# A change to a kernel

A Trainium2 kernel in Tile for eight cores. Each change is traced through the code before it is run; then its result is given, and at the end why.

## The inputs

From the reference program:

~~~python
kernel_name = 'mk_recurrent_d1_jaxref_r4_c70a21'
~~~

The reference program's inputs, by name, type and shape, before any split over the cores:

~~~text
L0_attn_x: bfloat16 [4, 1024, 256]
L0_attn_W_q: bfloat16 [256, 256]
L0_attn_W_k: bfloat16 [256, 256]
L0_attn_W_v: bfloat16 [256, 256]
L0_attn_W_o: bfloat16 [256, 256]
L0_ffn_wqkv: bfloat16 [2, 256, 1536]
L0_ffn_q_scale: bfloat16 [2, 64]
L0_ffn_k_scale: bfloat16 [2, 64]
L0_ffn_wo: bfloat16 [2, 512, 256]
L0_ffn_ln_g: bfloat16 [2, 256]
L0_ffn_ln_b: bfloat16 [2, 256]
L0_ffn_w1: bfloat16 [2, 256, 1364]
L0_ffn_b1: bfloat16 [2, 1364]
L0_ffn_w2: bfloat16 [2, 682, 256]
L0_ffn_b2: bfloat16 [2, 256]
~~~

## The kernel

This version passes the check below. Parts that the changes do not touch are left out, as marked.

~~~python
import contextlib
import ml_dtypes
import numpy as np
from concourse import bass, mybir
from concourse.kernels.custom_comms.operand import DstId, remote_transfer
from concourse.kernels.custom_comms.subchip_allgather import plan
from concourse.libnrt import TRN2_NUM_CORES_PER_NODE, PhysicalAddress, get_dma_mask_from_physical, logical_to_physical_core_id
BF = mybir.dt.bfloat16
F32 = mybir.dt.float32
AF = mybir.ActivationFunctionType
ALU = mybir.AluOpType
ENG = mybir.EngineType
GROUPS = [list(range(8))]
HID = 682
LN_EPS = 1e-5
DH = 64
SEGS = [[(1, 0, 2, 0), (3, 2, 2, 256)], [(0, 0, 1, 0), (2, 1, 2, 128), (4, 3, 1, 384)]]
def input_shard_spec():
    return {
        "L0_attn_x": (("core_a", "core_b"), None, None),
        "L0_attn_W_q": ("hbm", None),
        "L0_attn_W_k": ("hbm", None),
        "L0_attn_W_v": ("hbm", None),
    }
def _tables():
    half = np.arange(0, DH, 2, dtype=np.float64)
    inv = 1.0 / 10000.0 ** (half / DH)
    t = np.arange(-128, 512, dtype=np.float64)
    fr = t[:, None] * inv[None, :]
    base = (half + 0.4 * DH) / (1.4 * DH)
    sc = base[None, :] ** ((t[:, None] - 192.0) / 64.0)
    cos, sin = np.cos(fr), np.sin(fr)
    cols = [(cos * sc).T[:, 128:], (sin * sc).T[:, 128:], (cos / sc).T, (sin / sc).T]
    return np.concatenate(cols, 1).astype(ml_dtypes.bfloat16)
def _consts():
    out = np.zeros((128, 512), np.float32)
    p = np.arange(128)
    out[:, 0:128] = np.eye(128)
    out[:, 128:256] = np.eye(128) - 1.0 / 256.0
    out[:, 256:384] = np.where(p[None, :] > p[:, None], -1e30, 0.0)
    out[:, 384:512] = p[:, None] // 32 == p[None, :] // 32
    return out.astype(ml_dtypes.bfloat16)
def gather(tc, every, fin, blocks):
    NODE = TRN2_NUM_CORES_PER_NODE
    same = plan(2, 0) == plan(2, 1)
    with tc.collective(replica_groups=GROUPS, shared_outs=[every[:]], sems=4, alternate_barrier_sems=True) as cc:
        for b in blocks:
            for arm in tc.SwitchCoreId([ENG.Pool], n=NODE if same else 4 * NODE):
                node = arm.node_id_4 & 1
                first = arm.logical % NODE // 8 * 8
# ... lines 51 to 53 left out
                masks = [get_dma_mask_from_physical(c, cores[0]) for c in cores]
                cc.remote_dma_fused([remote_transfer(dst_ids=[DstId(rid=pa.rid, pnc=pa.pnc)], dma_engine_mask=masks[me], remote_sem=cc.sems[b].sem, src=fin[:, b, :], dst=every[:, b, me, :])])
                for n in range(4) if b == 3 and me == 0 else ():
                    cc.wait_inc(cc.sems[n], sum(m.bit_count() for m in masks), acquire=[every[:, n]])
def chunk(c):
    return (c * 128, 128 if c < 5 else 42)
def kernel(tc, ins, outs):
    nc = tc.nc
    sel_np = np.zeros((8, 128, 2), np.float32)
    sel_np[1::2, :, 0] = 1.0
    consts = (nc.inline_tensor(sel_np.reshape(8 * 128, 2), name="sel_tab"), nc.inline_tensor(_tables(), name="rot_tab"), nc.inline_tensor(_consts(), name="cst_tab"))
    pids = (nc.vector.partition_id(), nc.sync.partition_id())
    with tc.tile_pool(name="chk", bufs=1) as chk:
        unsafe = program(tc, ins, outs, consts, pids, chk)
        with tc.If(unsafe != 0):
            program(tc, ins, outs, consts, pids, None)
def program(tc, ins, outs, consts, pids, chk):
# ... lines 71 to 73 left out
    mmul = nc.tensor.matmul
    sel_d, tab_d, cst_d = consts
    pid_v, pid_s = pids
    exact = chk is None
    if not exact:
        rcs = chk.tile([128, 128], F32, name="rcs")
        rok = chk.tile([128, 128], F32, name="rok")
        cnt = chk.tile([128, 1], F32, name="cnt")
        cntb = chk.tile([128, 1], BF, name="cntb")
        cnts = chk.tile([128, 8, 1], BF, name="cnts")
        bad = chk.tile([1, 8], F32, name="bad")
        badi = chk.tile([1, 1], mybir.dt.int32, name="badi")
    with contextlib.ExitStack() as ctx:
        E = ctx.enter_context
        cst = E(tc.tile_pool(name="cst", bufs=1))
        wk = E(tc.tile_pool(name="wk", bufs=2))
        psS = E(tc.psum_pool(name="psS", bufs=3))
        psA = E(tc.psum_pool(name="psA", bufs=1))
        psM = E(tc.psum_pool(name="psM", bufs=1))
        E(tc.manual_schedule(engines={ENG.Activation, ENG.DVE, ENG.PE, ENG.Pool}))
        def mm():
            return psM.tile([128, 512], F32, name="mm", tag="mm")
        def mmb():
            return psM.tile([128, 1024], BF, name="mmb", tag="mm")
        def S2():
            return psS.tile([128, 2, 512], F32, name="S2", tag="S2")
        def S2b():
            return psS.tile([128, 2, 1024], BF, name="S2b", tag="S2")
        def rsqrt(dst, src, bias):
            nc.scalar.activation(dst, src, AF.Ln, bias=bias)
            nc.scalar.activation(dst, dst, AF.Exp, scale=-0.5)
        nc.scalar.preload_act_table_set("natural_log_exp_and_others")
        wsrc = cst.tile([128, 512], BF, name="wsrc")
        nc.gpsimd.memset(wsrc[:], 0.5)
        def pre(p, n):
            for _ in range(n):
                mmul(p, wsrc[:, 0:128], wsrc[:], start=True, stop=True)
        hv = pid_v % 2
        half = cst.tile([128, 1], BF, name="half")
        nc.vector.tensor_copy(half[:], wsrc[:, bass.ds(hv * 256, 1)])
        epsc = cst.tile([128, 1], F32, name="epsc")
        nc.gpsimd.memset(epsc[:], LN_EPS)
        tiny = cst.tile([128, 1], F32, name="tiny")
        nc.gpsimd.memset(tiny[:], 1e-30)
        xs = cst.tile([128, 8, 256], BF, name="xs")
# ... lines 119 to 121 left out
        cons = cst.tile([128, 512], BF, name="cons")
        nc.sync.dma_start(out=cons[:], in_=cst_d[:, :])
        ident, cen, negM, heads = cons[:, 0:128], cons[:, 128:256], cons[:, 256:384], cons[:, 384:512]
        wA = {}
        for n in ("q", "k", "v"):
            wA[n] = cst.tile([128, 256], BF, name="wA" + n)
            nc.scalar.dma_start(out=wA[n][:], in_=ins["L0_attn_W_" + n][:, :])
        wrot = [cst.tile([128, 2, 2, 2, 8, 32], BF, name=f"wrot{l}", tag="wrot") for l in range(2)]
        wqkv = [cst.tile([128, 2, 1536], BF, name=f"wqkv{l}", tag="wqkv") for l in range(2)]
        wo = [cst.tile([128, 4, 256], BF, name=f"wo{l}") for l in range(2)]
        w1 = [cst.tile([128, 2, 2 * HID], BF, name=f"w1{l}") for l in range(2)]
        w2 = [cst.tile([128, 6, 256], BF, name=f"w2{l}") for l in range(2)]
        rowt = cst.tile([33, 4 * 256 + 2 * HID], BF, name="rowt")
        rows = [rowt[0:1, :], rowt[32:33, :]]
        qks = [cst.tile([128, 128], BF, name=f"qks{l}") for l in range(2)]
        tab = cst.tile([128, 2304], BF, name="tab")
        tabq = [cst.tile([128, 2, 2, 512], BF, name=f"tabq{l}", tag="tabq") for l in range(2)]
        tabk = [cst.tile([128, 2, 2, 640], BF, name=f"tabk{l}", tag="tabk") for l in range(2)]
        woA = cst.tile([128, 2, 256], BF, name="woA")
        sel = cst.tile([128, 2], F32, name="sel")
        def load_qkv(l, eng):
            eng.dma_start(out=qks[l][:, 0:64], in_=ins["L0_ffn_q_scale"][l : l + 1, :].to_broadcast([128, 64]))
            eng.dma_start(out=qks[l][:, 64:128], in_=ins["L0_ffn_k_scale"][l : l + 1, :].to_broadcast([128, 64]))
            if l == 0:
                for i in range(4):
                    eng.dma_start(out=tab[32 * i : 32 * i + 32, :], in_=tab_d[:, :])
            eng.dma_start(out=wqkv[l][:], in_=ins["L0_ffn_wqkv"][l].rearrange("(k p) n -> p k n", p=128))
        def load_rest(l, eng):
            eng.dma_start(out=wo[l][:], in_=ins["L0_ffn_wo"][l].rearrange("(k p) n -> p k n", p=128))
            eng.dma_start(out=rows[l][:, 0:256], in_=ins["L0_ffn_ln_g"][l : l + 1, :])
            eng.dma_start(out=rows[l][:, 256:512], in_=ins["L0_ffn_ln_b"][l : l + 1, :])
            eng.dma_start(out=rows[l][:, 512:768], in_=ins["L0_ffn_b2"][l : l + 1, :])
            eng.dma_start(out=rows[l][:, 1024 : 1024 + 2 * HID], in_=ins["L0_ffn_b1"][l : l + 1, :])
            eng.dma_start(out=w1[l][:], in_=ins["L0_ffn_w1"][l].rearrange("(k p) n -> p k n", p=128))
            eng.dma_start(out=w2[l][:, 0:5, :], in_=ins["L0_ffn_w2"][l, 0:640].rearrange("(k p) n -> p k n", p=128))
            eng.dma_start(out=w2[l][0:42, 5, :], in_=ins["L0_ffn_w2"][l, 640:682])
# ... lines 158 to 163 left out
        WT = {n: cst.tile([128, 2, 2, 4, 32], BF, name="WT" + n) for n in ("q", "k")}
        for n in ("q", "k"):
            nc.gpsimd.memset(WT[n][:], 0.0)
        xnT = cst.tile([128, 2, 129 + 1024], BF, name="xnT")
        nc.gpsimd.memset(xnT[:, :, 0:129], 0.0)
        VA = cst.tile([128, 8, 8, 17], BF, name="VA")
        nc.gpsimd.memset(VA[:, :, :, 16:17], 1.0)
        ones = cst.tile([128, 64], BF, name="ones")
        nc.gpsimd.memset(ones[:], 1.0)
        zrow = cst.tile([33, 128], BF, name="zrow")
        nc.gpsimd.memset(zrow[:], 0.0)
        inv256 = cst.tile([128, 128], BF, name="inv256")
        nc.gpsimd.memset(inv256[:], 1.0 / 256.0)
        ncen = cst.tile([128, 128], BF, name="ncen")
        nc.gpsimd.memset(ncen[:], -1.0 / 256.0)
        WTv = cst.tile([128, 2, 128], BF, name="WTv")
        QT = cst.tile([128, 2, 1024], BF, name="QT")
        KT = cst.tile([128, 2, 1024], BF, name="KT")
        KM = cst.tile([128, 4, 2, 1024], BF, name="KM", tag="KM")
        for i in range(2):
            nc.gpsimd.memset(KM[:].bitcast(F32)[:, :, :, 256 * i : 256 * i + 256], 0.0)
        woT = cst.tile([128, 3, 256], BF, name="woT")
        oA = cst.tile([128, 8, 2, 4, 16], BF, name="oA")
        oP = cst.tile([128, 512], BF, name="oP")
        def k_apart(half):
            for j in range(4):
                r, t = slice(32 * j, 32 * j + 32), slice(512 * half, 512 * half + 512)
                nc.gpsimd.tensor_copy(KM[r, j, :, t], KT[r, :, t])
        def a_prep():
            pt = S2b()
            for i, n in enumerate(("k", "q", "v")):
                for k in range(2):
                    nc.tensor.transpose(pt[:, 0, 256 * i + 128 * k : 256 * i + 128 * k + 128], wA[n][:, 128 * k : 128 * k + 128], ident)
            for i, n in enumerate(("k", "q", "v")):
                for k in range(2):
                    v = pt[:, 0, 256 * i + 128 * k : 256 * i + 128 * k + 128]
                    if n == "v":
                        nc.scalar.copy(out=WTv[:, k, :], in_=v)
                    else:
                        nc.scalar.copy(out=WT[n][:, k, :, :, 0:16], in_=v.rearrange("p (g h d) -> p g h d", g=2, h=4))
        def a_qkv():
            half = 0
            tok = slice(129 + 512 * half, 129 + 512 * half + 512)
            for n, dst in (("k", KT), ("q", QT)):
                S = S2()
                for g in range(2):
                    for k in range(2):
                        mmul(S[:, g, :], WT[n][:, k, g].rearrange("p a b -> p (a b)"), xnT[:, k, tok], start=(k == 0), stop=(k == 1))
                nc.scalar.copy(out=dst[:, :, 512 * half : 512 * half + 512], in_=S[:])
                if n == "k":
                    k_apart(0)
            yield
            p = mm()
            for b in range(4):
                for k in range(2):
                    mmul(p[:, 128 * b : 128 * b + 128], xnT[:, k, 129 + 512 * half + 128 * b : 257 + 512 * half + 128 * b], WTv[:, k, :], start=(k == 0), stop=(k == 1))
            nc.scalar.copy(out=VA[:, 4 * half : 4 * half + 4, :, 0:16], in_=p[:].rearrange("p (n h d) -> p n h d", n=4, h=8))
        def a_qkv1():
            tok = slice(641, 1153)
            for n, dst in (("k", KT), ("q", QT)):
                for g in range(2):
                    p = psA.tile([128, 512], F32, name="kq", tag="acc")
                    for k in range(2):
                        mmul(p[:], WT[n][:, k, g].rearrange("p a b -> p (a b)"), xnT[:, k, tok], start=(k == 0), stop=(k == 1))
                    nc.scalar.copy(out=dst[:, g, 512:1024], in_=p[:])
                    if n == "k" and g == 1:
                        k_apart(1)
                    yield
            p = psA.tile([128, 512], F32, name="v", tag="acc")
            for b in range(4):
                for k in range(2):
                    mmul(p[:, 128 * b : 128 * b + 128], xnT[:, k, 641 + 128 * b : 769 + 128 * b], WTv[:, k, :], start=(k == 0), stop=(k == 1))
            nc.scalar.copy(out=VA[:, 4:8, :, 0:16], in_=p[:].rearrange("p (n h d) -> p n h d", n=4, h=8))
        def a_units(depth):
            pend = []
            def group(qh, g):
                acc, nk = [], 4 * qh + 4
                def pv(kb, hp, P):
                    if not acc:
                        acc.append(psA.tile([128, 4, 4, 17], F32, name="acc", tag="acc"))
                    for j in range(2):
                        jj = 2 * hp + j
                        for q in range(max(0, kb - 4 * qh), 4):
                            mmul(acc[0][:, q, jj, :], P[:, j, 128 * q : 128 * q + 128], VA[:, kb, 4 * g + jj, :], start=(kb == 0 and jj == 0 and q == 0), stop=(kb == nk - 1 and jj == 3 and q == 3))
                    if (kb, hp) == (nk - 1, 1):
                        u0 = 64 + 32 * qh + 16 * g
                        rc = wk.tile([128, 16], F32, name="rcA") if exact else rcs[:, u0 : u0 + 16]
                        rc = rc[:, 0:16].rearrange("p (a b) -> p a b", a=4)
                        nc.vector.reciprocal(rc.unsqueeze(3), acc[0][:, :, :, 16:17])
                        nc.vector.tensor_tensor(oA[:, 4 * qh : 4 * qh + 4, g], acc[0][:, :, :, 0:16], rc.unsqueeze(3).to_broadcast([128, 4, 4, 16]), op=ALU.mult)
                return pv
            for qh in range(2):
                for g in range(2):
                    nk = 4 * qh + 4
                    pv = group(qh, g)
                    if exact:
                        nmA = wk.tile([128, 4, 4], BF, name="nmA")
                        for q in range(4):
                            n = 128 * (4 * qh + q + 1)
                            for jj in range(4):
                                r = slice(32 * jj, 32 * jj + 32)
                                S = S2()
                                lhs = QT[r, g, 512 * qh + 128 * q : 512 * qh + 128 * q + 128]
                                for b in range((n + 511) // 512):
                                    w = min(512, n - 512 * b)
                                    last = n <= 512 * b + 512
                                    mmul(S[:, b, 0:w], lhs, KT[r, g, 512 * b : 512 * b + w], start=True, stop=not last)
                                    if last:
                                        mmul(S[:, b, w - 128 : w], ident, negM, start=False, stop=True)
                                mx = wk.tile([128, 1], F32, name="mx")
                                nc.vector.tensor_reduce(mx[:], S[:].rearrange("p a b -> p (a b)")[:, 0:n], axis=mybir.AxisListType.X, op=ALU.max)
                                nc.vector.tensor_scalar(nmA[:, q, jj : jj + 1], mx[:], -1.0, None, op0=ALU.mult)
                    for kb in range(nk):
                        q0 = max(0, (kb - 4 * qh) * 128)
                        for hp in range(2):
                            S = S2()
                            for j in range(2):
                                jj = 2 * hp + j
                                mmul(S[:, j, q0:512], KM[:, jj, g, 128 * kb : 128 * kb + 128], QT[:, g, 512 * qh + q0 : 512 * qh + 512], start=True, stop=not exact)
                                for q in range(q0 // 128, 4) if exact else ():
                                    mmul(S[:, j, 128 * q : 128 * q + 128], nmA[:, q, jj : jj + 1].to_broadcast([128, 128]), ident, start=False, stop=(q == 3))
                            P = wk.tile([128, 2, 512], BF, name="PA", bufs=depth + 2)
                            nc.scalar.activation(P[:, :, q0:512], S[:, :, q0:512], AF.Exp, scale=0.25)
                            if kb >= 4 * qh:
                                v = P[:, :, q0 : q0 + 128]
                                nc.gpsimd.affine_select(v, v, pattern=[[0, 2], [1, 128]], base=0, channel_multiplier=-1, compare_op=ALU.is_ge, fill=0.0)
                            pend.append((pv, kb, hp, P))
                            if len(pend) > depth:
                                f, *a = pend.pop(0)
                                f(*a)
                            yield
            for f, *a in pend:
                f(*a)
        mv8 = cst.tile([128, 8, 2], F32, name="mv8")
        nm8 = cst.tile([128, 8], F32, name="nm8")
        rs8 = cst.tile([128, 8], F32, name="rs8")
        xn8 = cst.tile([128, 8, 256], BF, name="xn8", tag="h")
        def ln_stats(i):
            st = wk.tile([128, 6], F32, name="st")
            nc.vector.bn_stats(st[:], xs[:, i, :])
            nc.vector.bn_aggr(mv8[:, i, :], st[:])
        def ln_rs(g):
            rs = rs8[:, 4 * g : 4 * g + 4]
            rsqrt(rs, mv8[:, 4 * g : 4 * g + 4, 1], epsc[:])
            nc.vector.scalar_tensor_tensor(nm8[:, 4 * g : 4 * g + 4], mv8[:, 4 * g : 4 * g + 4, 0], -1.0, rs, op0=ALU.mult, op1=ALU.mult)
        def ln_xn(i, act):
            if act:
                nc.scalar.activation(xn8[:, i, :], xs[:, i, :], AF.Identity, scale=rs8[:, i : i + 1], bias=nm8[:, i : i + 1])
            else:
                nc.vector.tensor_scalar(xn8[:, i, :], xs[:, i, :], mv8[:, i, 0:1], rs8[:, i : i + 1], op0=ALU.subtract, op1=ALU.mult)
        def ln_tr(g, act, n):
            pt = S2b()
            for i in range(4 * g, 4 * g + 4):
                for k in range(2):
                    c = 512 * k + 128 * (i - 4 * g)
                    nc.tensor.transpose(pt[:, 0, c : c + 128], xn8[:, i, k * 128 : k * 128 + 128], ident)
            o, v = xnT[:, :, 129 + g * 512 : 641 + g * 512], pt[:, 0, :].rearrange("p (k t) -> p k t", k=2)
            if act:
                nc.scalar.copy(out=o, in_=v)
            else:
                nc.vector.tensor_copy(o, v)
            pre(S2()[:, 0, :], n)
        qc = [cst.tile([128, 4], F32, name=f"qc{l}") for l in range(2)]
        gb = [cst.tile([128, 6], F32, name=f"gb{l}") for l in range(2)]
        b1c = [cst.tile([128, 12], F32, name=f"b1c{l}") for l in range(2)]
        def prep_rot(l):
            wv = wqkv[l][:, :, 0:1024].rearrange("p k (i h s d) -> p k i h s d", i=2, h=8, s=2)
            for r in range(2):
                for k in range(2):
                    nc.gpsimd.tensor_copy(wrot[l][:, k, :, r], wv[:, k, :, :, r])
        def prep_scales(l):
            pc = mm()
            for i in range(4):
                for j in range(4):
                    mmul(pc[32 * j : 32 * j + 32, i : i + 1], qks[l][0:1, 32 * i : 32 * i + 32], ones[0:1, 0:1], start=True, stop=True, tile_position=(0, 32 * j))
            nc.vector.tensor_copy(qc[l][:], pc[:, 0:4])
            for i, t in enumerate((tabq[l], tabk[l])):
                n = 512 + 128 * i
                for cs in range(2):
                    for r in range(2):
                        nc.vector.tensor_scalar(t[:, cs, r, :], tab[:, 1024 * i + n * cs : 1024 * i + n * cs + n], qc[l][:, 2 * i + r : 2 * i + r + 1], None, op0=ALU.mult)
        def prep_ffn(l):
            o1 = ones[32 * l : 32 * l + 1, 0:1]
            S = S2()
# ... lines 348 to 352 left out
            lnb = wk.tile([128, 2], BF, name="lnb")
# ... lines 354 to 363 left out
        def pair_exchange(recv, send):
            NODE = TRN2_NUM_CORES_PER_NODE
            same = plan(2, 0) == plan(2, 1)
            with tc.collective(replica_groups=GROUPS, shared_outs=[recv], sems=1, alternate_barrier_sems=True) as cc:
                for arm in tc.SwitchCoreId([ENG.Pool], n=NODE if same else 4 * NODE):
                    me = arm.logical % NODE
                    peer = logical_to_physical_core_id(me ^ 1, arm.node_id_4 & 1, trn_type="TRN2")
                    mask = get_dma_mask_from_physical(arm.pa.phys, peer)
                    pa = PhysicalAddress.from_phys(peer)
                    cc.remote_dma_fused([remote_transfer(dst_ids=[DstId(rid=pa.rid, pnc=pa.pnc)], dma_engine_mask=mask, remote_sem=cc.sems[0].sem, src=send(me % 2), dst=recv)])
                cc.wait_inc(cc.sems[0], 16, acquire=[recv])
        class Unit:
            def __init__(self, l, xin, qkT, i, G, n_pre=0):
# ... lines 377 to 380 left out
                self.tt = wk.tile([128, 2, 2, 512], BF, name="tt", bufs=2)
                self.sq = wk.tile([128, 2, 512], BF, name="sq", bufs=2)
                self.sb = wk.tile([128, 2, 512], BF, name="sb", bufs=3)
                self.S = S2()
                pre(self.S[:, 0, :], n_pre)
                for g, k in ((G, 0), (G, 1)) if own else ((0, 0), (0, 1), (1, 0), (1, 1)):
                    for r in range(2):
                        o = self.S[:, r, :] if own else self.S[:, r, 128 * g : 128 * g + 128]
                        w = wrot[l][:, k, i, r, 4 * g : 4 * g + 4].rearrange("p h d -> p (h d)")
                        mmul(o, w, xin[:, k, 129 - k : 641 - k] if own else xin[:, k, 1 - k : 129 - k], start=(k == 0), stop=(k == 1))
            def copy(self):
                nc.scalar.copy(out=self.sb[:, :, 0 : self.n], in_=self.S[:, :, 0 : self.n])
            def squares(self):
                b = self.sb[:, :, 0 : self.n]
                nc.vector.tensor_tensor(self.sq[:, :, 0 : self.n], b, b, op=ALU.mult)
            def products(self):
                if self.own:
                    t = tabk[self.l][:, :, :, 128:640] if self.i else tabq[self.l][:]
                    nc.vector.tensor_tensor(self.tt[:], self.sb[:].unsqueeze(1).to_broadcast([128, 2, 2, 512]), t, op=ALU.mult)
                    return
                b = self.sb[:, :, 0:256].rearrange("p r (c t) -> p r c t", c=2)
                for cs in range(2):
                    o = self.tt[:, cs, :, 0:256].rearrange("p r (c t) -> p r c t", c=2)
                    nc.vector.tensor_tensor(o, b, tabk[self.l][:, cs, :, 0:128].unsqueeze(2).to_broadcast([128, 2, 2, 128]), op=ALU.mult)
            def adds(self, eng):
                v = lambda cs, r: self.tt[:, cs, r, 0 : self.n] if self.own else self.tt[:, cs, r, 0 : self.n].rearrange("p (c t) -> p c t", c=2)
                o = lambda r: self.q[:, r] if self.own else self.q[:, :, r]
                eng.tensor_tensor(o(0), v(0, 0), v(1, 1), op=ALU.subtract)
                eng.tensor_tensor(o(1), v(0, 1), v(1, 0), op=ALU.add)
            def sums(self):
                self.ps = mm()
                for r in range(2):
                    mmul(self.ps[:, 0 : self.n], heads, self.sq[:, r, 0 : self.n], start=(r == 0), stop=(r == 1))
            def inv(self):
                self.ri = wk.tile([128, 512], F32, name="ri", bufs=3)
                ln = wk.tile([128, 512], F32, name="lnr", bufs=1)
                nc.scalar.activation(ln[:, 0 : self.n], self.ps[:, 0 : self.n], AF.Ln, bias=tiny[:])
                nc.scalar.activation(self.ri[:, 0 : self.n], ln[:, 0 : self.n], AF.Exp, scale=-0.5)
            def scale(self):
                w = self.n if self.own else 128
                for g in range(self.n // w):
                    q = self.q if self.own else self.q[:, g]
                    ri = self.ri[:, w * g : w * g + w].unsqueeze(1).to_broadcast([128, 2, w])
                    nc.vector.scalar_tensor_tensor(q, ri, 1e12, q, op0=ALU.min, op1=ALU.mult)
        def b_v(l, xin, vt, b, n, copy, n_pre=0):
            S = S2()
            pre(S[:, 0, :], n_pre)
            for i in range(n):
                c0 = (b + i) * 128 + 1
                for k in range(2):
                    mmul(S[:, i, :], xin[:, k, c0 - k : c0 - k + 128], wqkv[l][:, k, 1024:1536], start=(k == 0), stop=(k == 1))
            copy(vt[:, b : b + n, :, 0:64], S[:, 0:n].rearrange("p n (a b) -> p n a b", a=8))
        if exact:
            nmB = cst.tile([128, 8, 5, 1], BF, name="nmB")
            hal = cst.tile([128, 1], BF, name="hal")
            nc.vector.tensor_scalar(hal[:], sel[:, 0:1], 1.0, 1e30, op0=ALU.subtract, op1=ALU.mult)
        def b_max(qkT, G):
            for j in range(4):
                p = slice(32 * j, 32 * j + 32)
                S = S2()
                for w in range(4):
                    o = S[:, w // 2, 256 * (w % 2) : 256 * (w % 2) + 256]
                    for r in range(2):
                        mmul(o, qkT[p, 0, G, r, 128 + 128 * w : 256 + 128 * w], qkT[p, 1, G, r, 128 * w : 128 * w + 256], start=(r == 0 and w % 2 == 0), stop=False, tile_position=(32 * j, 0))
                    if w == 0:
                        mmul(o[:, 0:128], ident, hal[:].to_broadcast([128, 128]), start=False, stop=False)
                    mmul(o[:, 0:128], negM, ident, start=False, stop=False)
                    mmul(o[:, 128:256], ident, negM, start=False, stop=(w % 2 == 1))
                mx = wk.tile([128, 4], F32, name="mxB")
                nc.vector.tensor_reduce(mx[:].rearrange("p (a b) -> p a b", a=2), S[:].rearrange("p a (b c) -> p a b c", b=2), axis=mybir.AxisListType.X, op=ALU.max)
                nc.vector.tensor_scalar(nmB[:, 4 * G + j, 0:4, 0], mx[:], -1.0, None, op0=ALU.mult)
                nc.vector.tensor_tensor(nmB[:, 4 * G + j, 4], nmB[:, 4 * G + j, 0], hal[:], op=ALU.add)
        def b_score(qkT, G, t, n):
            if exact and t == 0:
                b_max(qkT, G)
            S = [S2(), S2()]
            pre(S[0][:, 0, :], n)
            for kb, w, n, c in SEGS[t]:
                for r in range(2):
                    for j in range(4):
                        p = slice(32 * j, 32 * j + 32)
                        mmul(S[j // 2][:, j % 2, c : c + 128 * n], qkT[p, 1, G, r, kb * 128 : kb * 128 + 128], qkT[p, 0, G, r, 128 + w * 128 : 128 + (w + n) * 128], start=(c == 0 and r == 0), stop=False, tile_position=(32 * j, 0))
            Ps = []
            for a in range(2):
                for j in range(2):
                    for i in range(4) if exact else ():
                        m = nmB[:, 4 * G + 2 * a + j, 4 if t == 1 and i == 0 else i]
                        mmul(S[a][:, j, 128 * i : 128 * i + 128], m.to_broadcast([128, 128]), ident, start=False, stop=False)
                    mmul(S[a][:, j, :].rearrange("p (a b) -> p a b", a=4)[:, t::2, :], negM, ident.unsqueeze(1).to_broadcast([128, 2, 128]), start=False, stop=True)
                P = wk.tile([128, 2, 4, 128], BF, name="P", bufs=6)
                nc.scalar.activation(P[:].rearrange("p a b c -> p a (b c)"), S[a][:], AF.Exp, scale=8.0)
                v = P[:, :, 1 - t :: 2, :]
                nc.gpsimd.affine_select(v, v, pattern=[[0, 2], [0, 2], [-1, 128]], base=0, channel_multiplier=1, compare_op=ALU.is_ge, fill=0.0)
                Ps.append(P)
            return Ps
        def b_pv(l, vt, hp, Ps):
            oN = wk.tile([128, 4, 2, 64], BF, name="oN", bufs=3)
            num = S2()
            for j in range(2):
                nv = num[:, j, 0:260].rearrange("p (w d) -> p w d", w=4)
                for t in range(2):
                    for kb, w, n, c in SEGS[t]:
                        for i in range(n):
                            mmul(nv[:, w + i, :], Ps[t][:, j, c // 128 + i, :], vt[:, kb, 2 * hp + j, :], start=(t == 0 and c + i == 0), stop=(t == 1 and c + 128 * i == 384))
            nv = num[:, :, 0:260].rearrange("p j (w d) -> p j w d", w=4)
            u0 = 32 * l + 8 * hp
            rc = wk.tile([128, 8], F32, name="rc") if exact else rcs[:, u0 : u0 + 8]
            rc = rc[:, 0:8].rearrange("p (a b) -> p a b", a=2)
            nc.vector.reciprocal(rc.unsqueeze(3), nv[:, :, :, 64:65])
            nc.vector.tensor_tensor(oN[:].rearrange("p w j d -> p j w d"), nv[:, :, :, 0:64], rc.unsqueeze(3).to_broadcast([128, 2, 4, 64]), op=ALU.mult)
            return oN
        def b_tr(oT, hp, oN):
            pt = mmb()
            for w in range(4):
                nc.tensor.transpose(pt[:, 128 * w : 128 * w + 128], oN[:, w].rearrange("p a b -> p (a b)"), ident)
            nc.vector.tensor_copy(oT[:, hp, :], pt[:, 0:512])
        def b_layer(l, xin, x1, qkT, vt, oT, fill, side):
            nc.gpsimd.tensor_copy(vt[:, 1:5, :, 64:65], ones[:, 0:32].rearrange("p (a b c) -> p a b c", a=4, b=8))
            nc.gpsimd.tensor_copy(vt[:, 0, :, 64:65], sel[:, 0:1].unsqueeze(1).to_broadcast([128, 8, 1]))
            U = lambda i, G, n=0: Unit(l, xin, qkT, i, G, n)
            Ps, oN = {}, {}
            def score(G, t, k):
                for a, P in enumerate(b_score(qkT, G, t, k)):
                    Ps.setdefault(2 * G + a, []).append(P)
            def work(u, eng=None):
                u.products()
                u.adds(eng or nc.vector)
            if l == 1:
                b_v(l, xin, vt, 3, 2, nc.vector.tensor_copy, 5)
            q0 = U(0, 0, 4 if l == 0 else 0)
            q0.copy()
            q0.squares()
            fill(1)
            k0 = U(1, 0)
            next(side, None)
            q0.sums()
            work(q0)
            k0.copy()
            q0.inv()
            k0.squares()
            h = U(1, 2)
            next(side, None)
            k0.sums()
            work(k0)
            h.copy()
            k0.inv()
            q0.scale()
            h.squares()
            q1 = U(0, 1)
            next(side, None)
            h.sums()
            work(h)
            q1.copy()
            h.inv()
            k0.scale()
            q1.squares()
            fill(1)
            next(side, None)
            k1 = U(1, 1)
            q1.sums()
            work(q1)
            h.scale()
            k1.copy()
            q1.inv()
            k1.squares()
            score(0, 0, 0)
            b_v(l, xin, vt, 1, 2, nc.scalar.copy)
            next(side, None)
            k1.sums()
            work(k1)
            q1.scale()
            k1.inv()
            fill(1)
            k1.scale()
            next(side, None)
            fill(1)
            if l == 0:
                b_v(l, xin, vt, 3, 2, nc.vector.tensor_copy)
            score(0, 1, 0)
            fill(1)
            b_v(l, xin, vt, 0, 1, nc.scalar.copy)
            fill(4)
            oN[0] = b_pv(l, vt, 0, Ps[0])
            score(1, 0, 0)
            fill(4)
            if l == 0:
                prep_scales(1)
            oN[1] = b_pv(l, vt, 1, Ps[1])
            b_tr(oT, 0, oN[0])
            score(1, 1, 0)
            fill(4)
            b_tr(oT, 1, oN[1])
            fill(2)
            oN[2] = b_pv(l, vt, 2, Ps[2])
            fill(1)
            oN[3] = b_pv(l, vt, 3, Ps[3])
            b_tr(oT, 2, oN[2])
            fill(1)
            S = S2()
            for hp in range(4):
                if hp == 2:
                    b_tr(oT, 3, oN[3])
                for dc in (1, 0):
                    mmul(S[:, dc, :], wo[l][:, hp, dc * 128 : dc * 128 + 128], oT[:, hp, :], start=(hp == 0), stop=(hp == 3))
            for dc in (1, 0):
                nc.vector.tensor_tensor(x1[:, dc, 1:513], S[:, dc, :], xin[:, dc, 129:641], op=ALU.add)
        def edge(x1, ev):
            pair_exchange(ev[:], lambda h: x1[:, 1, 511:513])
            nc.vector.tensor_scalar(x1[:, 1, 0:1], ev[:, 1:2], sel[:, 0:1], None, op0=ALU.mult)
        def b_ln(l, x1, side):
            prep = prep_ffn(l)
            h = cst.tile([128, 2, 512], BF, name="h", tag="h")
            xc = S2()
            for k in range(2):
                for c in range(2):
                    mmul(xc[:, c, :], cen if k == c else ncen[:], x1[:, k, 1 - k : 513 - k], start=(k == 0), stop=(k == 1))
            next(prep)
            sq = wk.tile([128, 2, 512], BF, name="lsq", tag="sq", bufs=2)
            for c in range(2):
                nc.scalar.activation(sq[:, c], xc[:, c], AF.Square)
            next(side, None)
            v = mm()
            for c in range(2):
                mmul(v[:], inv256[:], sq[:, c], start=(c == 0), stop=(c == 1))
            rstd = wk.tile([128, 512], F32, name="rstd", tag="lnr", bufs=1)
            rsqrt(rstd[:], v[:], epsc[:])
            next(prep, None)
            next(side, None)
            if l == 0:
                pre(S2()[:, 0, :], 4)
            for c in range(2):
                nc.vector.scalar_tensor_tensor(h[:, c], xc[:, c], gb[l][:, c : c + 1], rstd[:], op0=ALU.mult, op1=ALU.mult)
            next(side, None)
            return h
        def b_ffn(l, h, down):
            hid = cst.tile([128, 6, 512], BF, name="hid", tag="hid")
            nc.scalar.preload_act_table_set("gelu_and_others")
            for c in range(6):
                s, w = chunk(c)
                S = S2()
                for part in (1, 0):
                    for k in range(2):
                        mmul(S[0:w, part, :], w1[l][:, k, part * HID + s : part * HID + s + w], h[:, k, :], start=(k == 0), stop=(k == 1))
                g = wk.tile([128, 512], BF, name="g")
                nc.scalar.activation(g[0:w, :], S[0:w, 1, :], AF.Gelu, bias=b1c[l][0:w, 6 + c : 7 + c])
                nc.vector.scalar_tensor_tensor(hid[0:w, c, :], S[0:w, 0, :], b1c[l][0:w, c : c + 1], g[0:w, :], op0=ALU.add, op1=ALU.mult)
                if c > 1:
                    down(hid, c - 2)
            down(hid, 4)
            down(hid, 5)
        ua = a_units(3)
        def fill(n):
            for _ in range(n):
                next(ua, None)
        xB = cst.tile([128, 2, 641], BF, name="xB")
        x1a = cst.tile([128, 2, 513], BF, name="x1a")
        x1b = cst.tile([128, 2, 513], BF, name="x1b")
        x2 = cst.tile([128, 2, 641], BF, name="x2")
        ev = [cst.tile([128, 2], BF, name=f"ev{l}") for l in range(2)]
        hr = cst.tile([128, 2, 129], BF, name="hr")
        hm = cst.tile([128, 2, 129], BF, name="hm")
        def attn_tiles(l):
            return (cst.tile([128, 2, 2, 2, 640], BF, name=f"qkT{l}", tag="qkT"), cst.tile([128, 5, 8, 65], BF, name=f"vt{l}", tag="vt"),
                    cst.tile([128, 4, 512], BF, name=f"oT{l}", tag="oT"))
        pre(S2()[:, 0, :], 8)
        for i in range(4):
            ln_stats(i)
        ln_rs(0)
        a_prep()
        pre(S2()[:, 0, :], 8)
        ln_stats(4)
        for i in range(4):
# ... lines 653 to 657 left out
        for i in range(4, 8):
            ln_xn(i, i % 2)
        qkv0, qkv1 = a_qkv(), a_qkv1()
        next(qkv0)
        ln_tr(1, False, 0)
        next(qkv0, None)
        nc.vector.tensor_copy(xB[:], xnT[:, :, bass.ds(hv * 512, 641)])
        prep_rot(0)
        prep_scales(0)
        qkT, vt, oT = attn_tiles(0)
        b_layer(0, xB, x1a, qkT, vt, oT, fill, qkv1)
        edge(x1a, ev[0])
        fill(2)
        prep_rot(1)
        xo = cst.tile([128, 4, 256], BF, name="xo")
        wsel = cst.tile([128, 2, 256], BF, name="wsel")
        def side0():
            nc.vector.tensor_copy(xo[:], xs[:, bass.ds(hv * 4, 4), :])
            pt = mmb()
            for e in range(2):
                for k in range(2):
                    nc.tensor.transpose(pt[:, 256 * k + 128 * e : 256 * k + 128 * e + 128], woA[:, e, 128 * k : 128 * k + 128], ident)
            nc.vector.tensor_copy(woT[:, 0:2, :], pt[:, 0:512].rearrange("p (k d) -> p k d", k=2))
            yield
            yield
            nc.vector.tensor_copy(woT[:, 2, :], woT[:, 0, :])
            nc.vector.tensor_copy(wsel[:], woT[:, bass.ds(hv, 2), :])
        h = b_ln(0, x1a, side0())
        dn = []
        def down0(hid, c):
            if c == 0:
                dn.append(S2())
            s, w = chunk(c)
            for dc in range(2):
                mmul(dn[0][:, dc, :], w2[0][0:w, c, dc * 128 : dc * 128 + 128], hid[0:w, c, :], start=(c == 0), stop=(c == 5))
        b_ffn(0, h, down0)
        nc.scalar.preload_act_table_set("natural_log_exp_and_others")
        res = lambda o, a, b: [nc.vector.scalar_tensor_tensor(o[:, dc], dn[0][:, dc, a:b], gb[0][:, 4 + dc : 5 + dc], x1a[:, dc, 1 + a : 1 + b], op0=ALU.add, op1=ALU.add) for dc in range(2)]
        res(hm[:], 383, 512)
        pair_exchange(hr[:].rearrange("p a b -> p (a b)"), lambda h: hm[:].rearrange("p a b -> p (a b)"))
        res(x2[:, :, 129:641], 0, 512)
        nc.vector.tensor_scalar(x2[:, :, 0:129], hr[:], sel[:, 0:1], None, op0=ALU.mult)
        qkT, vt, oT = attn_tiles(1)
        b_layer(1, x2, x1b, qkT, vt, oT, fill, iter(()))
        edge(x1b, ev[1])
        fill(48)
        oAf = oA[:].rearrange("p n g h d -> p (n g h d)")
        pair_exchange(oP[:], lambda h: oAf[:, 512 * (1 - h) : 1024 - 512 * h])
        every = cst.tile([128, 4, 8, 256], BF, name="every", tag="KM")
        if not exact:
            nc.gpsimd.memset(every[:].bitcast(F32), 0.0)
        fin = cst.tile([128, 4, 256], BF, name="fin")
        ov = out.rearrange("b (h n p) d -> p n (b h) d", h=2, n=4, p=128)
        oO = cst.tile([128, 512], BF, name="oO")
        sA = cst.tile([128, 2, 512], BF, name="sA")
        oS = cst.tile([128, 2, 512], BF, name="oS")
        def side1():
            nc.vector.tensor_copy(oO[:], oAf[:, bass.ds(hv * 512, 512)])
            pt = psA.tile([128, 2, 512], BF, name="oT", tag="acc")
            def tr(e, src):
                for b in range(4):
                    nc.tensor.transpose(pt[:, e, 128 * b : 128 * b + 128], src[:, 128 * b : 128 * b + 128], ident)
                nc.vector.tensor_copy(oS[:, e], pt[:, e])
            tr(0, oO)
            yield
            tr(1, oP)
            S = S2()
            for b in range(4):
                for e in range(2):
                    mmul(S[:, b // 2, 256 * (b % 2) : 256 * (b % 2) + 256], oS[:, e, 128 * b : 128 * b + 128], wsel[:, e, :], start=(e == 0), stop=(e == 1))
            yield
            for i in range(2):
                nc.vector.tensor_scalar(sA[:, i], S[:, i, :], 0.5, None, op0=ALU.mult)
        h = b_ln(1, x1b, side1())
        if not exact:
            nc.vector.tensor_scalar(rok[:], rcs[:], 1e-26, None, op0=ALU.is_ge)
            nc.vector.scalar_tensor_tensor(rok[:], rcs[:], 1e17, rok[:], op0=ALU.is_le, op1=ALU.mult)
            nc.vector.tensor_reduce(cnt[:], rok[:], axis=mybir.AxisListType.X, op=ALU.add)
            nc.vector.tensor_copy(cntb[:], cnt[:])
            with tc.collective(replica_groups=GROUPS, shared_outs=[cnts[:]], sems=1) as cc:
                cc.remote_dma_broadcast_einops(cnts[:], cntb[:], remote_sem=cc.sems[0], repeat="R p f -> S p R f")
                cc.wait_inc(cc.sems[0], 16, acquire=[cnts[:]])
        yt = []
        yt.append(S2())
        for b in range(4):
            y = yt[0][:, b // 2, 256 * (b % 2) : 256 * (b % 2) + 256]
            mmul(y, ones[32:33, 0:1].to_broadcast([1, 128]), rows[1][:, 512:768], start=(b % 2 == 0), stop=False)
            for k in range(2):
                mmul(y[:, 128 * k : 128 * k + 128], x1b[:, k, 1 + 128 * b : 129 + 128 * b], ident, start=False, stop=False)
        def down1(hid, c):
            if c == 3 and not exact:
                pt = mm()
                mmul(pt[0:1, 0:8], ones[:, 0:1], cnts[:].rearrange("p a b -> p (a b)"), start=True, stop=True)
                nc.vector.tensor_scalar(bad[:], pt[0:1, 0:8], float(128 * 128), None, op0=ALU.not_equal)
                with nc.allow_low_precision("counts of at most 8"):
                    nc.vector.tensor_reduce(badi[:], bad[:], axis=mybir.AxisListType.X, op=ALU.add)
            s, w = chunk(c)
            for b in range(4):
                y = yt[0][:, b // 2, 256 * (b % 2) : 256 * (b % 2) + 256]
                mmul(y, hid[0:w, c, 128 * b : 128 * b + 128], w2[1][0:w, c, :], start=False, stop=(c == 5 and b % 2 == 1))
        b_ffn(1, h, down1)
        def blocks():
            for b in (0, 2, 1, 3):
                d = slice(256 * (b % 2), 256 * (b % 2) + 256)
                y = yt[0][:, b // 2, d]
                th = wk.tile([128, 256], F32, name="th")
                nc.scalar.activation(th[:], y, AF.Tanh, scale=0.5)
                gg = wk.tile([128, 256], BF, name="gg")
                nc.vector.scalar_tensor_tensor(gg[:], th[:], 1.0, y, op0=ALU.add, op1=ALU.mult)
                nc.vector.tensor_tensor(gg[:], gg[:], sA[:, b // 2, d], op=ALU.mult)
                nc.vector.tensor_tensor(fin[:, b, :], gg[:], xo[:, b, :], op=ALU.add)
                yield b
        if exact:
            with tc.collective(replica_groups=GROUPS, shared_outs=[every[:]], sems=4) as cc:
                for b in blocks():
                    cc.remote_dma_broadcast_einops(every[:, b], fin[:, b, :], remote_sem=cc.sems[b], repeat="R p f -> S p R f")
                for b in range(4):
                    cc.wait_inc(cc.sems[b], 16, acquire=[every[:, b]])
                    (nc.sync if b % 2 else nc.scalar).dma_start(out=ov[:, b], in_=every[:, b])
            return None
        gather(tc, every, fin, blocks())
        for i, b in enumerate((0, 2, 1, 3)):
            (nc.sync if i % 2 else nc.scalar).dma_start(out=ov[:, b], in_=every[:, b])
        return nc.values_load(badi[:], min_val=0, max_val=8)
~~~

## The check

Each version is built for the chip and then run in the instruction-level simulator with its race detector on. The run must end, and the outputs must be finite and agree with the reference within bounds. A version can fail by a data race, a semaphore race, a deadlock, NaN or inf, wrong values, a read of memory that it has not written, or a refusal by the build. The simulator fills memory that was never written with NaN and refuses most reads of bytes that still belong to an earlier tile. Tile gives a tile its slot at its first write; tiles of one tag take their slots in the order in which the code first writes them, while other ready work may be reordered; a deadlock over slots is found when the kernel is built. The race detector takes semaphore waits and drains, with what follows from them, as order. Queue order serves between TensorE's matmuls and transposes, except in the row-tile case below; on another engine it does not order a compute instruction's write after an earlier compute instruction's read, whatever the distance. It also counts as data races, when nothing orders them, two engines on one PSUM bank and 32-partition quadrant, reads included; two matmuls from different row tiles of one tiling mode into one bank and quadrant; and two Pool instructions in which different Q7 cores both read or both write the same 16 partitions, the cores being counted from each operand's start partition. A wait on an engine's compute instruction covers its earlier compute instructions. Most reads of SBUF or PSUM bytes last written under another tensor's name are refused, padding included.

## Change 1, to the kernel above

~~~diff
--- before.py
+++ after.py
@@ -14,6 +14,7 @@
 HID = 682
 LN_EPS = 1e-5
 DH = 64
+FILLS = [[0, 2, 2, 1, 1, 1, 4, 4, 4, 2, 2, 1], [1, 1, 1, 1, 1, 0, 3, 3, 3, 1, 1, 1]]
 SEGS = [[(1, 0, 2, 0), (3, 2, 2, 256)], [(0, 0, 1, 0), (2, 1, 2, 128), (4, 3, 1, 384)]]
 def input_shard_spec():
     return {
@@ -494,7 +495,7 @@
             for w in range(4):
                 nc.tensor.transpose(pt[:, 128 * w : 128 * w + 128], oN[:, w].rearrange("p a b -> p (a b)"), ident)
             nc.vector.tensor_copy(oT[:, hp, :], pt[:, 0:512])
-        def b_layer(l, xin, x1, qkT, vt, oT, fill, side):
+        def b_layer(l, xin, x1, qkT, vt, oT, fills, side):
             nc.gpsimd.tensor_copy(vt[:, 1:5, :, 64:65], ones[:, 0:32].rearrange("p (a b c) -> p a b c", a=4, b=8))
             nc.gpsimd.tensor_copy(vt[:, 0, :, 64:65], sel[:, 0:1].unsqueeze(1).to_broadcast([128, 8, 1]))
             U = lambda i, G, n=0: Unit(l, xin, qkT, i, G, n)
@@ -505,12 +506,14 @@
             def work(u, eng=None):
                 u.products()
                 u.adds(eng or nc.vector)
+            def step():
+                fill(next(fills))
             if l == 1:
-                b_v(l, xin, vt, 3, 2, nc.vector.tensor_copy, 5)
-            q0 = U(0, 0, 4 if l == 0 else 0)
+                b_v(l, xin, vt, 3, 2, nc.vector.tensor_copy)
+            q0 = U(0, 0)
             q0.copy()
             q0.squares()
-            fill(1)
+            step()
             k0 = U(1, 0)
             next(side, None)
             q0.sums()
@@ -526,6 +529,7 @@
             k0.inv()
             q0.scale()
             h.squares()
+            step()
             q1 = U(0, 1)
             next(side, None)
             h.sums()
@@ -534,7 +538,7 @@
             h.inv()
             k0.scale()
             q1.squares()
-            fill(1)
+            step()
             next(side, None)
             k1 = U(1, 1)
             q1.sums()
@@ -550,32 +554,32 @@
             work(k1)
             q1.scale()
             k1.inv()
-            fill(1)
+            step()
             k1.scale()
             next(side, None)
-            fill(1)
+            step()
             if l == 0:
                 b_v(l, xin, vt, 3, 2, nc.vector.tensor_copy)
             score(0, 1, 0)
-            fill(1)
+            step()
             b_v(l, xin, vt, 0, 1, nc.scalar.copy)
-            fill(4)
+            step()
             oN[0] = b_pv(l, vt, 0, Ps[0])
             score(1, 0, 0)
-            fill(4)
+            step()
             if l == 0:
                 prep_scales(1)
             oN[1] = b_pv(l, vt, 1, Ps[1])
             b_tr(oT, 0, oN[0])
             score(1, 1, 0)
-            fill(4)
+            step()
             b_tr(oT, 1, oN[1])
-            fill(2)
+            step()
             oN[2] = b_pv(l, vt, 2, Ps[2])
-            fill(1)
+            step()
             oN[3] = b_pv(l, vt, 3, Ps[3])
             b_tr(oT, 2, oN[2])
-            fill(1)
+            step()
             S = S2()
             for hp in range(4):
                 if hp == 2:
@@ -594,6 +598,7 @@
             for k in range(2):
                 for c in range(2):
                     mmul(xc[:, c, :], cen if k == c else ncen[:], x1[:, k, 1 - k : 513 - k], start=(k == 0), stop=(k == 1))
+            next(side, None)
             next(prep)
             sq = wk.tile([128, 2, 512], BF, name="lsq", tag="sq", bufs=2)
             for c in range(2):
@@ -665,13 +670,14 @@
         prep_rot(0)
         prep_scales(0)
         qkT, vt, oT = attn_tiles(0)
-        b_layer(0, xB, x1a, qkT, vt, oT, fill, qkv1)
+        b_layer(0, xB, x1a, qkT, vt, oT, iter(FILLS[0]), qkv1)
         edge(x1a, ev[0])
-        fill(2)
+        fill(3)
         prep_rot(1)
         xo = cst.tile([128, 4, 256], BF, name="xo")
         wsel = cst.tile([128, 2, 256], BF, name="wsel")
         def side0():
+            yield
             nc.vector.tensor_copy(xo[:], xs[:, bass.ds(hv * 4, 4), :])
             pt = mmb()
             for e in range(2):
@@ -692,42 +698,50 @@
                 mmul(dn[0][:, dc, :], w2[0][0:w, c, dc * 128 : dc * 128 + 128], hid[0:w, c, :], start=(c == 0), stop=(c == 5))
         b_ffn(0, h, down0)
         nc.scalar.preload_act_table_set("natural_log_exp_and_others")
+        fill(2)
         res = lambda o, a, b: [nc.vector.scalar_tensor_tensor(o[:, dc], dn[0][:, dc, a:b], gb[0][:, 4 + dc : 5 + dc], x1a[:, dc, 1 + a : 1 + b], op0=ALU.add, op1=ALU.add) for dc in range(2)]
         res(hm[:], 383, 512)
         pair_exchange(hr[:].rearrange("p a b -> p (a b)"), lambda h: hm[:].rearrange("p a b -> p (a b)"))
         res(x2[:, :, 129:641], 0, 512)
         nc.vector.tensor_scalar(x2[:, :, 0:129], hr[:], sel[:, 0:1], None, op0=ALU.mult)
+        fill(2)
         qkT, vt, oT = attn_tiles(1)
-        b_layer(1, x2, x1b, qkT, vt, oT, fill, iter(()))
+        b_layer(1, x2, x1b, qkT, vt, oT, iter(FILLS[1]), iter(()))
         edge(x1b, ev[1])
-        fill(48)
         oAf = oA[:].rearrange("p n g h d -> p (n g h d)")
-        pair_exchange(oP[:], lambda h: oAf[:, 512 * (1 - h) : 1024 - 512 * h])
         every = cst.tile([128, 4, 8, 256], BF, name="every", tag="KM")
-        if not exact:
-            nc.gpsimd.memset(every[:].bitcast(F32), 0.0)
         fin = cst.tile([128, 4, 256], BF, name="fin")
         ov = out.rearrange("b (h n p) d -> p n (b h) d", h=2, n=4, p=128)
         oO = cst.tile([128, 512], BF, name="oO")
         sA = cst.tile([128, 2, 512], BF, name="sA")
         oS = cst.tile([128, 2, 512], BF, name="oS")
+        yt = []
         def side1():
+            fill(48)
+            pair_exchange(oP[:], lambda h: oAf[:, 512 * (1 - h) : 1024 - 512 * h])
+            if not exact:
+                nc.gpsimd.memset(every[:].bitcast(F32), 0.0)
             nc.vector.tensor_copy(oO[:], oAf[:, bass.ds(hv * 512, 512)])
+            yield
+            yt.append(S2())
+            for b in range(4):
+                y = yt[0][:, b // 2, 256 * (b % 2) : 256 * (b % 2) + 256]
+                mmul(y, ones[32:33, 0:1].to_broadcast([1, 128]), rows[1][:, 512:768], start=(b % 2 == 0), stop=False)
+                for k in range(2):
+                    mmul(y[:, 128 * k : 128 * k + 128], x1b[:, k, 1 + 128 * b : 129 + 128 * b], ident, start=False, stop=False)
+            yield
             pt = psA.tile([128, 2, 512], BF, name="oT", tag="acc")
-            def tr(e, src):
+            for e, src in enumerate((oO, oP)):
                 for b in range(4):
                     nc.tensor.transpose(pt[:, e, 128 * b : 128 * b + 128], src[:, 128 * b : 128 * b + 128], ident)
                 nc.vector.tensor_copy(oS[:, e], pt[:, e])
-            tr(0, oO)
-            yield
-            tr(1, oP)
-            S = S2()
+            S = [mm(), psA.tile([128, 512], F32, name="sA", tag="acc")]
             for b in range(4):
                 for e in range(2):
-                    mmul(S[:, b // 2, 256 * (b % 2) : 256 * (b % 2) + 256], oS[:, e, 128 * b : 128 * b + 128], wsel[:, e, :], start=(e == 0), stop=(e == 1))
+                    mmul(S[b // 2][:, 256 * (b % 2) : 256 * (b % 2) + 256], oS[:, e, 128 * b : 128 * b + 128], wsel[:, e, :], start=(e == 0), stop=(e == 1))
             yield
             for i in range(2):
-                nc.vector.tensor_scalar(sA[:, i], S[:, i, :], 0.5, None, op0=ALU.mult)
+                nc.vector.tensor_scalar(sA[:, i], S[i][:], 0.5, None, op0=ALU.mult)
         h = b_ln(1, x1b, side1())
         if not exact:
             nc.vector.tensor_scalar(rok[:], rcs[:], 1e-26, None, op0=ALU.is_ge)
@@ -737,13 +751,6 @@
             with tc.collective(replica_groups=GROUPS, shared_outs=[cnts[:]], sems=1) as cc:
                 cc.remote_dma_broadcast_einops(cnts[:], cntb[:], remote_sem=cc.sems[0], repeat="R p f -> S p R f")
                 cc.wait_inc(cc.sems[0], 16, acquire=[cnts[:]])
-        yt = []
-        yt.append(S2())
-        for b in range(4):
-            y = yt[0][:, b // 2, 256 * (b % 2) : 256 * (b % 2) + 256]
-            mmul(y, ones[32:33, 0:1].to_broadcast([1, 128]), rows[1][:, 512:768], start=(b % 2 == 0), stop=False)
-            for k in range(2):
-                mmul(y[:, 128 * k : 128 * k + 128], x1b[:, k, 1 + 128 * b : 129 + 128 * b], ident, start=False, stop=False)
         def down1(hid, c):
             if c == 3 and not exact:
                 pt = mm()
~~~

### Trace

1. Hunks in order.
 - `FILLS`: two lists of 12 counts.
 - `b_layer`: takes `fills`; each `fill(k)` becomes `step()`; one new `step()` after `h.squares()`; the warm-up counts of `b_v` and `U` are dropped.
 - `b_ln`: one more `next(side, None)` after the `xc` matmuls.
 - Top level: `fill(3)`, two new `fill(2)`, `side0` with a leading `yield`.
 - `side1`: takes over the last `fill(48)`, the `oP` exchange, the memset of `every` (tag KM) and the `yt` matmuls (tag S2). Its product moves from one S2 tile to one `mm` tile and one psA `acc` tile.

2. Does `next(fills)` ever run out? `step()` calls: after `q0.squares`, after `h.squares`, after `q1.squares`, after `k1.inv`, after `k1.scale`, after `score(0,1,0)`, after `b_v(..0,1..)`, after `score(1,0,0)`, after `score(1,1,0)`, after `b_tr(oT,1)`, after `oN[2]`, after `b_tr(oT,2)`. That is 12 calls for 12 entries, so no StopIteration.

3. Unit totals. `a_units` yields 8 times per group for qh=0 (nk=4, two hp) and 16 for qh=1: 2·8 + 2·16 = 48. FILLS[0] sums to 24, then 3, 2 and 2 give 31, and FILLS[1] sums to 17, so 48. The trailing `fill(48)` in `side1` resumes once more and runs the `for f, *a in pend` flush. Every `oA` write is therefore issued before the exchange reads it.

4. The new distribution moves units earlier relative to `side`, which in layer 0 is `qkv1`. Both use psA: `psA = E(tc.psum_pool(name="psA", bufs=1))`, tag "acc". Users are `acc.append(psA.tile([128, 4, 4, 17], F32, name="acc", tag="acc"))` and `a_qkv1`'s `p = psA.tile([128, 512], F32, name="kq", tag="acc")`, four kq tiles and then one `v`. Question: can a group's `acc` be open when a kq tile needs the single slot?

5. When a group opens its `acc`: `ua = a_units(3)`. Each unit appends to `pend`, and `if len(pend) > depth` pops one.
 - Units 1, 2 and 3 (kb,hp = 0,0; 0,1; 1,0) leave lengths 1, 2, 3, with no pop.
 - Unit 4 (1,1) makes the length 4 > 3, so pv(0,0) runs, `acc` is empty, the tile is created and `mmul(acc[0][...], start=True)` writes it.
 So the slot is taken in the fourth unit.

6. When `acc` is released: its last readers are the `reciprocal` and the `tensor_tensor` under `if (kb, hp) == (nk - 1, 1)`, that is (3,1), the eighth entry. With three entries lagging, it is popped in unit 11. Before that, pv(0,1) through pv(3,1) must write the same tile on TensorE.

7. Layer 0 by hand, side calls as n#.
 - `step()` 1: FILLS[0][0] = 0, units done 0.
 - After `k0 = U(1,0)`: n#1, k g=0.
 - After `h = U(1,2)`: n#2, k g=1 and `k_apart(1)`.
 - After `h.squares()`: `step()` 2 = 2 units, done 2.
 - After `q1 = U(0,1)`: n#3, q g=0.
 - After `q1.squares()`: `step()` 3 = 2 units, done 4. Unit 4 writes the group's `acc`.
 - Next line, `next(side, None)`: n#4, q g=1. This makes a kq tile with tag "acc" and writes it by matmul.
 - n#5 (after `b_v(l, xin, vt, 1, 2, ...)`) does the same for `v`.
 Before the change only two units ran ahead of n#5 (fill(1), fill(1)), and the fourth came after `k1.scale()`, past the last `qkv1` tile. The old counts kept the two users apart; the new ones do not.

8. Was `qkv1` perhaps advanced earlier? It is made on `qkv0, qkv1 = a_qkv(), a_qkv1()`; between there and `b_layer` only `next(qkv0)` calls stand, in printed lines. The lines left out (653 to 657) come before its creation. So n#4 really is the fourth kq tile.

9. Can the kq write go later, or the group finish first? The pool has one slot, so the kq's first write must wait for the release of group 0's `acc`. That release waits for pv(0,1) through pv(3,1), which the code emits in units 5 to 11: unit 5 at `step()` 4, units 6 and 7 at steps 5 and 6, and units 8 to 11 at step 7. All lie after n#4 in TensorE's order. `E(tc.manual_schedule(engines={ENG.Activation, ENG.DVE, ENG.PE, ENG.Pool}))` names PE, so its instructions keep the written order. The kq matmul stands ahead of the pv matmuls it waits for: a cycle. ScalarE shows the same shape: `nc.scalar.copy(out=dst[:, g, 512:1024], in_=p[:])` stands ahead of the Exps that produce the P tiles of units 5 to 11. The Trainium skill (PSUM page) says a bank is 2 KiB per partition, so each 2048-byte kq tile fills one; no second slot exists under bufs=1.

10. The same path runs with `exact` true, but the first call already meets the cycle.

11. Remaining places, briefly. In `side1`, `pt` (acc) is read by the two `oS` copies before the `sA` tile takes the slot, and group accs are closed by `fill(48)`: in order. The `mm` tile of `side1` comes after `v` has been read by the Ln in `rsqrt`, and is read by the 0.5 multiply before down1's `mm()`. `mm` and `sA` are fp32 and the multiply has one PSUM input per instruction, which is legal.

12. With `exact` false, `every` is now first written in `side1` after all `KM` readers have been issued; `yt` is filled before `b_ffn`, where `down1` uses it. In `b_ln`, `side0` gains a leading yield to match the added `next`, so its work lands where it did. `prep_ffn` is left out in part, so S2 use at `next(prep)` is not judged.

13. Forecast: the index, count and operand checks close, but in layer 0 the fourth `qkv1` tile asks for the only psA "acc" slot just after group 0 has opened its accumulator, and TensorE's fixed order puts the closing matmuls behind it. That is met on every schedule and ahead of anything numerical, so the build should report a slot deadlock.

Verdict before the run: it deadlocks (chance of passing: 4 in 100).

### Result

The version deadlocked.

~~~text
concourse.bass_interp.DeadlockException: Deadlock detected!
Tile wqkv1_150 (needed by I-194, InstDMACopy from kernel.py::149) is waiting for a slot of tag 'wqkv' of pool 'cst' (bufs=1); all of that tag's slots are held by wqkv0_149.
Tile kq_520 (needed by I-521, InstMatmult from kernel.py::228) is waiting for a slot of tag 'acc' of pool 'psA' (bufs=1); all of that tag's slots are held by acc_511.
If the tiles on a line above must be live at the same time, raise bufs= for their tag or give some of them another tag.
Core 0, ins I-522, InstMatmult from kernel.py::228 deadlocked waiting for instruction I-521, InstMatmult from kernel.py::228 to start in instruction I-522
Core 0, ins I-523, InstTensorCopy from kernel.py::229 deadlocked waiting for instruction I-522, InstMatmult from kernel.py::228 to complete in instruction I-523
Core 0, ins I-528, InstMatmult from kernel.py::391 deadlocked waiting for instruction I-522, InstMatmult from kernel.py::228 to start in instruction I-528
Core 0, ins I-529, InstMatmult from kernel.py::391 deadlocked waiting for instruction I-528, InstMatmult from kernel.py::391 to start in instruction I-529
Core 0, ins I-530, InstMatmult from kernel.py::391 deadlocked waiting for instruction I-528, InstMatmult from kernel.py::391 to start in instruction I-530
Core 0, ins I-533, InstMatmult from kernel.py::414 deadlocked waiting for instruction I-531, InstMatmult from kernel.py::391 to start in instruction I-533
Core 0, ins I-534, InstMatmult from kernel.py::414 deadlocked waiting for instruction I-533, InstMatmult from kernels/tile
~~~

## Trying a fix

Steps 5 to 9 found this fault. The message's `kq_520`, needed by I-521 at line 228, is the fourth kq tile; `acc_511` is the accumulator opened by unit 4. With at most three units of `FILLS[0]` before the `v` tile no `acc` is open there, so one unit moves to the fourth `step()`.

~~~diff
--- before.py
+++ after.py
@@ -15,5 +15,5 @@
 LN_EPS = 1e-5
 DH = 64
-FILLS = [[0, 2, 2, 1, 1, 1, 4, 4, 4, 2, 2, 1], [1, 1, 1, 1, 1, 0, 3, 3, 3, 1, 1, 1]]
+FILLS = [[0, 2, 1, 2, 1, 1, 4, 4, 4, 2, 2, 1], [1, 1, 1, 1, 1, 0, 3, 3, 3, 1, 1, 1]]
 SEGS = [[(1, 0, 2, 0), (3, 2, 2, 256)], [(0, 0, 1, 0), (2, 1, 2, 128), (4, 3, 1, 384)]]
 def input_shard_spec():
~~~

Three units leave `pend` at length three, so no `acc` opens before the fifth `next(side, None)` writes `v`. Unit 4 then follows the last reader of `v` in written order. `FILLS[0]` still has 12 entries and sums to 24, so the total stays 48 and no tile grows. The main risk is hidden: `yt` now takes an S2 slot inside `b_ln` beside `xc`, and left-out lines of `prep_ffn` may need more than the third slot. Chance of passing: 86 in 100.

The patched version passed the check.

The run confirms that moving one unit behind the `v` tile ends the deadlock, and no second fault shows; the patched version was not run on a chip. The patch cures the fault. It gives up one of the two filler units after `q1.squares()`. A larger depth in `a_units(3)` is another place, since it opens `acc` later; that was not run. The S2 risk tied to left-out lines of `prep_ffn` did not come about.

## Why change 1 failed

The deciding rule is that a tile's first write waits for the release of its tag's only slot, while TensorE keeps the written order. The slot count comes from `bufs=1` in the code and from the message; the kept order comes from `manual_schedule`, and the result bears it out. Before the change only two units ran ahead of `a_qkv1`'s last tile, and unit 4 came after `k1.scale()`. The `wqkv1` line is likely a consequence: `wqkv0` still has readers in the stalled layer 0.

On a chip. The build stops while the instructions are being ordered, so no program exists and nothing reaches a chip.

The trace in hindsight. The forecast was right, by the right cause. Steps 5 to 7 and 9 decided it.

Step 8 is false in "only `next(qkv0)` calls stand": `ln_tr(1, False, 0)`, the `xB` copy, `prep_rot(0)` and `prep_scales(0)` stand there too. None of them advances `qkv1`, so the count of side steps is unaffected.

Step 9 took from the name `manual_schedule` that PE keeps the written order; the result bears that out. Step 12 left `prep_ffn`'s S2 use open because of left-out lines; the patched version passed with it. The trace named no second fault, and the run of the patched version showed none.

To carry over. When filler work is redistributed among steps that share a one-slot tag, list for each group which unit opens the tag's tile and which closes it, counting the lag of the pending queue. Check that no other user of the tag is written between those two units on an engine whose order is fixed.
